# A change to a kernel

A Trainium2 kernel in raw Bass. Each change is traced through the code before it is run; then its result is given, and at the end why.

## The inputs

The reference program's inputs, by name, type and shape:

~~~text
x: float32 [16, 64, 128]
ctx_1024: float32 [16, 64, 128]
fside_Bx1xSxS2_0: float32 [16, 1, 64, 64]
mask_Bx1xSxS2_bf0: bool [16, 1, 64, 64]
L0_xattn_Wq: float32 [128, 128]
L0_xattn_Wo: float32 [128, 128]
L0_xattn_W1: float32 [512, 128]
L0_xattn_b1: float32 [512]
L0_xattn_W2: float32 [128, 512]
L0_xattn_b2: float32 [128]
L0_xattn_g1: float32 [128]
L0_xattn_be1: float32 [128]
L0_xattn_g2: float32 [128]
L0_xattn_be2: float32 [128]
L0_ffn_gate_w: float32 [8, 128]
L0_ffn_gate_b: float32 [8]
L0_ffn_expert_w: float32 [8, 128, 128]
L0_ffn_expert_b: float32 [8, 128]
L1_xattn_Wq: float32 [1024, 128]
L1_xattn_Wk: float32 [1024, 128]
L1_xattn_Wv: float32 [1024, 128]
L1_xattn_Wo: float32 [128, 1024]
L1_ffn_W1: float32 [128, 512]
L1_ffn_b1: float32 [512]
L1_ffn_W2: float32 [512, 128]
L1_ffn_b2: float32 [128]
L1_ffn_ln_gamma: float32 [128]
L1_ffn_ln_beta: float32 [128]
L1_ffn_Wr: float32 [128, 8]
L1_ffn_br: float32 [8]
~~~

## The kernel

This version passes the check below. Parts that the changes do not touch are left out, as marked.

~~~python
from contextlib import ExitStack
import concourse.bass as bass
from concourse import mybir
ALU = mybir.AluOpType
ACT = mybir.ActivationFunctionType
AX = mybir.AxisListType.X
F32 = mybir.dt.float32
BF16 = mybir.dt.bfloat16
I32 = mybir.dt.int32
U8 = mybir.dt.uint8
U16 = mybir.dt.uint16
P = 128
TILES = 8
HALVES = 2
TH = TILES // HALVES
HEADS = 16
BITS = 31
HIGH_BITS = 15
EPS = 1e-5
FAR = -3.0e38
def schedule():
    todo = []
    rounds = iter(range(BITS))
    def do(name, *n):
        todo.append((name, n))
    def count(n=1):
        for _ in range(n):
            r = next(rounds, None)
            if r is not None:
                do("round", r)
    keys = iter(range(HEADS))
    early_keys = iter(range(HEADS - 2))
    def key_products(n, last=False):
        for _ in range(n):
            if not last and next(early_keys, None) is None:
                return
            h = next(keys, None)
            if h is not None:
                do("keys1", h)
    def attention0(g):
        first = g * TH
        for i in range(TH + 2):
            if i < TH:
                do("expand_keys0", first + i)
                if i % 2 == 0:
                    do("values0", (first + i) // 2)
                do("scores0", first + i)
            if 1 <= i <= TH:
                do("transpose_probs0", first + i - 1)
            key_products(2 if g == 0 else 1)
            count()
            if 2 <= i:
                do("attend0", first + i - 2)
        do("project0", g)
    def feed_forward0(g):
        do("norm", "x1", g)
        do("transpose", "x1", g)
        key_products(1)
        count()
        for f in range(0, 4, 2):
            do("up0", g, f)
        do("down0", g)
    def experts(g):
        do("norm", "ffn0", g)
        count()
        do("norm", "experts", g)
        do("transpose", "experts", g)
        do("gate", g)
        for t in range(g * TH, g * TH + TH):
            do("experts", t)
            count()
        do("norm", "attn1", g)
        do("transpose", "attn1", g)
    def attention1(g):
        first = g * TH
        for i in range(TH + 2):
            if i < TH:
                do("scores1", first + i)
                do("values1", first + i)
            if 1 <= i <= TH:
                do("transpose_probs1", first + i - 1)
            count()
            if 2 <= i:
                do("attend1", first + i - 2)
    def mixture(g):
        do("norm", "moe", g)
        do("transpose", "moe", g)
        do("norm", "router", g)
        do("transpose", "router", g)
        do("router", g)
        for e in range(2):
            for f in range(0, 4, 2):
                do("up1", g, e, f)
            do("down1", g, e)
    do("transpose_w0")
    do("transpose_ctx")
    do("project_k0")
    do("norm", "attn0", 0)
    do("norm", "attn0", 1)
    for g in range(HALVES):
        do("transpose", "attn0", g)
        do("project_q0", g)
    do("start_rounds")
    do("weight_T", "wo1")
    for part in range(2):
        do("fold_weights", "qk", part)
    for part in range(2):
        do("fold_weights", "vo", part)
    attention0(0)
    do("weight_T", "ffn0")
    do("weight_T", "experts")
    attention0(1)
    feed_forward0(0)
    feed_forward0(1)
    key_products(HEADS, last=True)
    experts(0)
    experts(1)
    attention1(0)
    attention1(1)
    count(BITS)
    do("end_rounds")
    mixture(0)
    mixture(1)
    return todo
def products(item):
    step, n = item
    return {
        "transpose_w0": [("small", "act")],
        "transpose_ctx": [("big", "act")],
        "project_k0": [("big", "act")],
        "project_q0": [("small", "act")],
        "weight_T": [("big", "act")],
        "fold_weights": [("big", "act")],
        "values0": [("small", "dve")],
        "scores0": [("big", "dve")],
        "transpose_probs0": [("big", "act")],
        "attend0": [("small", "dve")],
        "project0": [("small", "act"), ("small", "dve")],
        "transpose": [("small", "act")],
        "up0": [("big", "act")],
        "down0": [("small", "dve")],
        "gate": [("small", "dve")],
        "experts": [("big", "act")],
        "keys1": [("big", "act")],
        "values1": [("big", "act")] * 2,
        "scores1": [("big", "dve")],
        "transpose_probs1": [("big", "act")],
        "attend1": [("small", "dve")],
        "router": [("small", "dve")],
        "up1": [("big", "act")],
        "down1": [("small", "dve")],
        "round": [("small", "dve")] if step == "round" and n[0] >= 1 else [],
        "end_rounds": [("small", "dve")] * 2,
    }.get(step, [])
class Rings:
    SLOTS = {"big": 3, "small": 2}
    def __init__(self, todo):
        self.slot, self.filled, self.drained, self.before = {}, {}, {}, {}
        order = {"big": [], "small": []}
        drains = {"act": 0, "dve": 0}
        for item in todo:
            for j, (ring, drain) in enumerate(products(item)):
                key, n = (*item, j), len(order[ring])
                self.slot[key] = (ring, n % self.SLOTS[ring])
# ... lines 165 to 169 left out
class Buffers:
    def __init__(self, todo, steps, count):
        users = [item for item in todo if item[0] in steps]
        self.at = {item: n % count for n, item in enumerate(users)}
        self.before = {item: users[n - count] if n >= count else None for n, item in enumerate(users)}
def build(nc, a, out):
    B, S, D = a["x"].shape
    TOK = B * S
    TC = TH * P
    H, HP = HEADS, HEADS // 2
    DK0 = D // H
    DK1 = a["L1_xattn_Wq"].shape[0] // H
    E = a["L0_ffn_gate_w"].shape[0]
    F = a["L0_xattn_W1"].shape[0]
    FC = F // P
    KEYS = a["ctx_1024"].shape[1]
    VW = 2 * DK0 + 2
    SCALE0 = 1.0 / float(D) ** 0.5
    SPARSITY, GAIN = 0.1, 0.8
    sizes = [F * D, F * D, F, D]
    low = [max(1, int(n * SPARSITY / 2)) for n in sizes]
    high = [n - k + 1 for n, k in zip(sizes, low)]
    GROUP = P // 4
    RW, RB = F * D // GROUP, F // GROUP
    BY_DVE = RW // 2
    assert TOK == TILES * P and S == 64 and KEYS == 64 and D == P and DK1 == 64 and F == 4 * P and E == 8
    todo = schedule()
    rings = Rings(todo)
    norms = [n for step, n in todo if step == "norm"]
    work_ring = Buffers(todo, ("scores0", "scores1", "experts"), 3)
    probs_ring = Buffers(todo, ("transpose_probs0", "transpose_probs1"), 2)
    wide_ring = Buffers(todo, ("expand_keys0", "values1"), 2)
    v0_ring = Buffers(todo, ("values0",), 2)
    with ExitStack() as ctx:
        def sb(name, shape, dt=F32):
            return ctx.enter_context(nc.sbuf_tensor(name, shape, dt))
        named = {}
        def sem(name):
            if name not in named:
                named[name] = ctx.enter_context(nc.semaphore(name))
            return named[name]
        xt = sb("xt", [P, TILES, D])
        ctx_tok = sb("ctx_tok", [P, TILES, D])
# ... lines 213 to 233 left out
        wq1, wk1, wv1, wo1 = (raw1[:, i] for i in range(4))
# ... lines 235 to 243 left out
        groups = sb("groups", [P, P])
# ... lines 245 to 262 left out
        keys1 = sb("keys1", [P, H, TOK])
# ... lines 264 to 283 left out
        x1 = expert_w
# ... lines 285 to 305 left out
        big = [ctx.enter_context(nc.psum_tensor(f"big{i}", [P, 2, 512], F32)) for i in range(Rings.SLOTS["big"])]
        small = [ctx.enter_context(nc.psum_tensor(f"small{i}", [P, 512], F32)) for i in range(Rings.SLOTS["small"])]
        def psum(key):
            ring, n = rings.slot[key]
            return big[n] if ring == "big" else small[n]
        def wait_filled(eng, step, n=(), j=0):
            ring, count = rings.filled[(step, n, j)]
            eng.wait_ge(sem(f"{ring}_filled"), count)
        def wait_drained(eng, step, n=(), j=0):
            who, count = rings.drained[(step, n, j)]
            eng.wait_ge(sem(f"{who}_drained"), count)
        def wait_norm(eng, name, g):
            eng.wait_ge(sem("norm_done"), norms.index((name, g)) + 1)
        def wait_work_free(eng, item):
            before = work_ring.before[item]
            if before is not None and before[0] == "experts":
                eng.wait_ge(sem("expert_added"), before[1][0] + 1)
            elif before is not None:
                wait_filled(eng, f"transpose_probs{before[0][-1]}", before[1])
        def wait_wide_free(eng, item):
            before = wide_ring.before[item]
            if before is not None:
                wait_filled(eng, "scores0" if before[0] == "expand_keys0" else "attend1", before[1])
        def work_of(step, t):
            return work[:, work_ring.at[(step, (t,))]]
        def probs_of(layer, t):
            return probs_T[:, probs_ring.at[(f"transpose_probs{layer}", (t,))]]
        for name in ("big_filled", "small_filled", "act_drained", "dve_drained"):
            sem(name)
        tok = lambda ap: ap.rearrange("(t b) s d -> (b s) t d", b=2)
        half_tiles = lambda g: slice(g * TH, g * TH + TH)
        LOADS = [
            ("ctx", ctx_tok[:], tok(a["ctx_1024"])),
# ... lines 339 to 372 left out
        for name, _, _ in LOADS:
            loaded[name] = loaded.get(name, 0) + 16
            sem(f"loaded_{name}")
        def wait_loaded(eng, name):
            eng.wait_ge(sem(f"loaded_{name}"), loaded[name])
        def searched(ranked, r):
            if r < HIGH_BITS:
                return ranked[:].bitcast(U16).rearrange("p (n two) -> p n two", two=2)[:, :, 1]
            return ranked[:]
        block = ctx.enter_context(nc.Block())
        @block.sync
        def _(sp):
# ... lines 385 to 392 left out
            for g in range(HALVES):
                sp.wait_ge(sem("x_done"), TH * (g + 1))
                sp.dma_start(out_tok[:, half_tiles(g)], xt[:, half_tiles(g)]).then_inc(sem("stored"), 16)
            sp.wait_ge(sem("stored"), 16 * HALVES)
        @block.gpsimd
        def _(pool):
# ... lines 399 to 406 left out
            pool.wait_ge(sem("pool_step"), 4)
            nc.gpsimd.affine_select(out=head_mask[:], in_=head_mask[:], compare_op=ALU.is_ge, fill=0.0, base=DK0 - 1,
                                    pattern=[[DK0, H]], channel_multiplier=-1).then_inc(sem("pool_step"), 1)
            pool.wait_ge(sem("pool_step"), 5)
            def by_head(ap):
                return ap.unsqueeze(2).broadcast_to([P, H, KEYS])
            for step, n in todo:
                if step == "norm":
                    tiles, k = half_tiles(n[1]), norms.index(n)
                    pool.wait_ge(sem("var_ready"), k + 1)
                    nc.gpsimd.tensor_tensor(rstd[:, tiles], var_eps[:, tiles], half_exp[:],
                                            ALU.pow).then_inc(sem("rstd_ready"), 1)
                elif step == "expand_keys0":
                    t = n[0]
                    wait_drained(pool, "project_k0")
                    wait_wide_free(pool, (step, n))
                    dst = wide[:, wide_ring.at[(step, n)]].rearrange("p (h k) -> p h k", h=H)
                    nc.gpsimd.tensor_tensor(dst, k0_T[:, t * P:t * P + P].unsqueeze(1).broadcast_to([P, H, P]),
                                            head_mask[:].unsqueeze(2).broadcast_to([P, H, P]),
                                            ALU.mult).then_inc(sem("keys0_expanded"), 1)
                elif step in ("scores0", "scores1"):
                    t, buf = n[0], work_of(step, n[0])
                    pool.wait_ge(sem(f"max{step[-1]}_ready"), t + 1)
                    nc.gpsimd.tensor_tensor(buf, buf, by_head(row_max[:, t]),
                                            ALU.subtract).then_inc(sem(f"shifted{step[-1]}"), 1)
                elif step == "transpose_probs1":
                    t, buf = n[0], work_of("scores1", n[0])
                    pool.wait_ge(sem("inverse1"), t + 1)
                    nc.gpsimd.tensor_tensor(buf, buf, by_head(row_inv[:, t]), ALU.mult).then_inc(sem("probs1"), 1)
        @block.scalar
        def _(act):
            def drain(dst, key, src=None, func=ACT.Copy, last=True, **kw):
                wait_filled(act, *key)
                ins = nc.scalar.activation(dst, psum(key)[:] if src is None else src, func, **kw)
                if last:
                    ins.then_inc(sem("act_drained"), 1)
            def two(ap):
                return ap.rearrange("p (a n) -> p a n", a=2)
            def exponentials(layer, t, buf):
                act.wait_ge(sem(f"shifted{layer}"), t + 1)
                nc.scalar.activation(buf, buf, ACT.Exp).then_inc(sem(f"exp{layer}"), 1)
            for step, n in todo:
                key = (step, n, 0)
                if step == "transpose_w0":
                    ps = psum(key)
                    drain(wq0_T[:], key, ps[:, 0:D], last=False)
                    drain(wo0_T[:], key, ps[:, D:2 * D], last=False)
                    drain(gate_w_T[:], key, ps[:, 2 * D:2 * D + E], last=False)
                    drain(b1_cols[:], key, ps[:, 3 * D:3 * D + 2 * FC])
                elif step == "transpose_ctx":
                    drain(two(ctx_T[:]), key)
                elif step == "project_k0":
                    drain(two(k0_T), key)
                elif step == "project_q0":
                    drain(q0_T[:, n[0] * TC:n[0] * TC + TC], key)
                elif step == "transpose":
                    dst = ctx_T if n[0] == "router" else xn_T
                    drain(dst[:, n[1] * TC:n[1] * TC + TC], key)
                elif step == "weight_T":
                    if n[0] == "ffn0":
                        drain(w1_0T[:], key, psum(key)[:, 0], last=False)
                        drain(w2_0T[:].rearrange("p c d -> p (c d)"), key, psum(key)[:, 1])
                    else:
                        dst = expert_w_T if n[0] == "experts" else wo1_T
                        drain(two(dst[:].rearrange("p e d -> p (e d)")), key)
                elif step == "fold_weights":
                    dst = (qk_w if n[0] == "qk" else vo_w)[:, n[1] * HP:n[1] * HP + HP]
                    drain(dst.rearrange("p (h w) d -> p w h d", w=2), key,
                          psum(key)[:].rearrange("p w (h d) -> p w h d", d=D))
                elif step in ("scores0", "scores1"):
                    exponentials(int(step[-1]), n[0], work_of(step, n[0]))
                elif step in ("transpose_probs0", "transpose_probs1"):
                    layer, before = int(step[-1]), probs_ring.before[(step, n)]
                    if before is not None:
                        wait_filled(act, f"attend{before[0][-1]}", before[1])
                    drain(two(probs_of(layer, n[0]).rearrange("p h q -> p (h q)")), key)
                elif step == "project0":
                    drain(att_T[:], key)
                elif step == "up0":
                    g, f = n
                    wait_drained(act, "fold_weights", ("vo", 1))
                    for j in range(2):
                        drain(hidden[:, g, f + j], key, psum(key)[:, j], ACT.Gelu, last=(j == 1),
                              bias=b1_0[:, f + j:f + j + 1])
                elif step == "keys1":
                    drain(two(keys1[:, n[0]]), key)
                elif step == "gate":
                    act.wait_ge(sem("gate_shifted"), n[0] + 1)
                    w = weights[:, half_tiles(n[0])]
                    nc.scalar.activation(w, w, ACT.Exp).then_inc(sem("gate_exp"), 1)
                elif step == "experts":
                    wait_work_free(act, (step, n))
                    drain(two(work_of(step, n[0]).rearrange("p h k -> p (h k)")), key, func=ACT.Gelu)
                elif step == "values1":
                    wait_wide_free(act, (step, n))
                    for b in range(2):
                        dst = wide[:, wide_ring.at[(step, n)], b * HP * D:(b + 1) * HP * D]
                        drain(two(dst), (step, n, b))
                elif step == "router":
                    act.wait_ge(sem("router_shifted"), n[0] + 1)
                    w = weights[:, half_tiles(n[0])]
                    nc.scalar.activation(w, w, ACT.Exp).then_inc(sem("router_exp"), 1)
                elif step == "up1":
                    g, e, f = n
                    if e == 1:
                        act.wait_ge(sem("bias_perturbed"), 1)
                    if g == 1:
                        wait_filled(act, "down1", (0, e))
                    for j in range(2):
                        drain(hidden[:, e, f + j], key, psum(key)[:, j], ACT.Gelu_apprx_tanh, last=(j == 1),
                              bias=(b1_1 if e == 0 else b1_p)[:, f + j:f + j + 1])
                elif step == "round":
                    r = n[0]
                    act.wait_ge(sem("tried"), r + 1)
                    if r >= 1:
                        wait_filled(act, "round", (r,))
                    keys = searched(ranked_w, r)[:, BY_DVE:RW]
                    nc.scalar.activation(below[:, BY_DVE:RW], keys, ACT.Sign, bias=under_tried[:, 0:1],
                                         accum_out=signs[:, 0:1]).then_inc(sem("signs_ready"), 1)
        @block.vector
        def _(dve):
            V = nc.vector
            steps = [0]
            def step_done(ins):
                steps[0] += 1
                ins.then_inc(sem("dve_step"), 1)
                return steps[0]
            def after(n):
                dve.wait_ge(sem("dve_step"), n)
            def drained(ins):
                ins.then_inc(sem("dve_drained"), 1)
            def across(row, tiles=TH):
                return row[:].unsqueeze(1).broadcast_to([P, tiles, row.shape[-1]])
            def wide8(ap):
                return ap.broadcast_to([P, TH, E])
# ... lines 542 to 567 left out
            def ones_beside_values():
                wait_filled(dve, "fold_weights", ("vo", 1))
                after(step_done(V.memset(v0, 0.0)))
                for h2 in range(2):
                    for i in range(2):
                        at = 2 * DK0 + h2
                        m = step_done(V.memset(v0[64 * h2:64 * h2 + 64, i, :, :, at:at + 1], 1.0))
                after(m)
            def norm(n):
                name, g = n
                tiles = range(g * TH, g * TH + TH)
                half = half_tiles(g)
                src = {"x1": res, "ffn0": res, "router": xn}.get(name, xt)
                gain, shift = {"x1": ("row_g1", "row_be1"), "ffn0": ("row_g2", "row_be2"),
                               "router": ("row_gamma", "row_beta")}.get(name, (None, None))
                dst = xn if gain is None else x1
                if name == "attn0":
                    wait_loaded(dve, "x")
                for t in tiles:
                    m = step_done(V.bn_stats(stats[:, t], src[:, t]))
                after(m)
                for t in tiles:
                    m = step_done(V.bn_aggr(moments[:, t], stats[:, t]))
                after(m)
                V.tensor_scalar(var_eps[:, half], moments[:, half, 1], EPS, None, ALU.add)\
                 .then_inc(sem("var_ready"), 1)
                dve.wait_ge(sem("rstd_ready"), norms.index(n) + 1)
                for t in tiles:
                    ins = V.tensor_scalar(dst[:, t], src[:, t], moments[:, t, 0:1], rstd[:, t:t + 1],
                                          ALU.subtract, ALU.mult)
                    if gain is None and t == tiles[-1]:
                        ins.then_inc(sem("norm_done"), 1)
                    else:
                        m = step_done(ins)
                if gain is not None:
                    after(m)
                    wait_loaded(dve, "rows")
# ... lines 605 to 610 left out
                if name == "ffn0":
                    after(step_done(V.tensor_tensor(xt[:, half], xt[:, half], x1[:, half], ALU.add)))
            def scores(layer, n):
                t, item = n[0], (f"scores{layer}", n)
                key = (*item, 0)
                wait_filled(dve, *key)
                wait_work_free(dve, item)
                added = (mask_add if layer == 0 else fside)[:, t].unsqueeze(1).broadcast_to([P, H, KEYS])
                buf = work_of(*item[:1], t)
                drained(V.scalar_tensor_tensor(out=buf, in0=psum(key)[:].rearrange("p a (h k) -> p (a h) k", k=KEYS),
                                               scalar=SCALE0 if layer == 0 else 1.0, in1=added,
                                               op0=ALU.mult, op1=ALU.add))
                wait_drained(dve, *key)
                V.tensor_reduce(row_max[:, t], buf, AX, ALU.max).then_inc(sem(f"max{layer}_ready"), 1)
            def attend0(n):
                t, key = n[0], ("attend0", n, 0)
                wait_filled(dve, *key)
                if t >= TH:
                    wait_filled(dve, "project0", (0,), 0)
                src = psum(key)[:, 0:HP * 2 * VW].rearrange("p (c b v) -> p c b v", b=2, v=VW)
                for b in range(2):
# ... lines 632 to 645 left out
            def start_rounds():
                wait_loaded(dve, "ranked")
                wait_loaded(dve, "ranked_b2")
                for ranked in (ranked_w, ranked_b):
                    m = step_done(V.tensor_scalar(ranked[:].bitcast(I32), ranked[:].bitcast(I32), 0x7FFFFFFF, None,
                                                  ALU.bitwise_and))
                after(m)
            def bit_of(r):
                top = HIGH_BITS if r < HIGH_BITS else BITS
                return float(1 << (top - 1 - r))
            def keep_or_not(r, key):
                wait_filled(dve, *key)
                drained(V.tensor_tensor(keep_bit[:], psum(key)[:, 0:2], rank[:], ALU.is_le))
                wait_drained(dve, *key)
                after(step_done(V.scalar_tensor_tensor(out=limit[:], in0=keep_bit[:], scalar=bit_of(r), in1=limit[:],
                                                       op0=ALU.mult, op1=ALU.add)))
# ... lines 662 to 674 left out
            def round_(r):
                if r >= 1:
                    keep_or_not(r - 1, ("round", (r,), 0))
                if r == HIGH_BITS:
                    low_keys()
                after(step_done(V.tensor_scalar(tried[:], limit[:], bit_of(r), None, ALU.add)))
                V.tensor_scalar(under_tried[:], tried[:, 0:1], -1.0, 0.5, ALU.mult, ALU.add).then_inc(sem("tried"), 1)
                for j, (ranked, mark, cols) in enumerate(((ranked_w, below, BY_DVE), (ranked_b, below_b, RB))):
                    V.tensor_scalar(mark[:, 0:cols], searched(ranked, r)[:, 0:cols], tried[:, j:j + 1], None,
                                    ALU.is_lt, ALU.add, accum_out=counted[:, j:j + 1]).then_inc(sem("counted"), 1)
            def perturb(src, dst, n, j, w, done):
                lo, hi = limits[:, j, 2 * w:2 * w + 1], limits[:, j, 2 * w + 1:2 * w + 2]
                after(step_done(V.tensor_scalar(size[:, 0:n].bitcast(I32), src.bitcast(I32), 0x7FFFFFFF, None,
                                                ALU.bitwise_and)))
                step_done(V.tensor_scalar(tier[:, 0:n], size[:, 0:n], hi, -2.0, ALU.is_ge, ALU.mult))
                after(step_done(V.tensor_scalar(tier2[:, 0:n], size[:, 0:n], lo, None, ALU.is_le)))
                after(step_done(V.scalar_tensor_tensor(out=tier[:, 0:n], in0=tier[:, 0:n], scalar=1.0,
                                                       in1=tier2[:, 0:n], op0=ALU.add, op1=ALU.min)))
                after(step_done(V.scalar_tensor_tensor(out=tier2[:, 0:n], in0=tier[:, 0:n], scalar=GAIN, in1=src,
                                                       op0=ALU.mult, op1=ALU.mult)))
                V.tensor_tensor(dst, tier2[:, 0:n], src, ALU.add).then_inc(sem(done), 1)
                dve.wait_ge(sem(done), 1)
            def end_rounds():
                keep_or_not(BITS - 1, ("end_rounds", (), 0))
                step_done(V.tensor_copy(limit_bits[:, 0], high_part[:]))
# ... lines 700 to 716 left out
                perturb(rows["row_y0"][:], rows["row_y1"][:], D, 1, 1, "row_perturbed")
            def gate(g):
                half = half_tiles(g)
                wait_drained(dve, "transpose", ("experts", g))
                own = slice(g * B // 2, (g + 1) * B // 2)
                after(step_done(V.tensor_reduce(pooled_T[:, own],
                                                xn_T[:, g * TC:g * TC + TC].rearrange("p (b s) -> p b s", s=S),
                                                AX, ALU.add)))
                V.tensor_copy(xn[:, half].rearrange("p t (b s) -> p (t b) s", b=2),
                              pooled_T[:, own].unsqueeze(2).broadcast_to([P, B // 2, S])).then_inc(sem("pooled"), 1)
                key = ("gate", (g,), 0)
                wait_filled(dve, *key)
                wait_loaded(dve, "rows")
                drained(V.scalar_tensor_tensor(out=logits[:, half],
                                               in0=psum(key)[:, 0:TH * E].rearrange("p (t e) -> p t e", e=E),
                                               scalar=1.0 / S, in1=across(row_gate_b), op0=ALU.mult, op1=ALU.add))
                wait_drained(dve, *key)
                for t in range(g * TH, g * TH + TH):
                    m = step_done(V.max(best[:, t], logits[:, t]))
                after(m)
                V.tensor_tensor(weights[:, half], logits[:, half], wide8(best[:, half, 0:1]), ALU.subtract)\
                 .then_inc(sem("gate_shifted"), 1)
                m = step_done(V.tensor_tensor(kept[:, half], logits[:, half], wide8(best[:, half, 1:2]), ALU.is_ge))
                dve.wait_ge(sem("gate_exp"), g + 1)
                after(m)
                after(step_done(V.tensor_tensor(weights[:, half], weights[:, half], kept[:, half], ALU.mult)))
                after(step_done(V.tensor_reduce(total[:, half], weights[:, half], AX, ALU.add)))
                after(step_done(V.reciprocal(total[:, half], total[:, half])))
                after(step_done(V.tensor_tensor(gates[:, half], weights[:, half],
                                                wide8(total[:, half].unsqueeze(2)), ALU.mult)))
            def router(g):
                half = half_tiles(g)
                key = ("router", (g,), 0)
# ... lines 750 to 763 left out
            for step, n in todo:
# ... lines 765 to 781 left out
                elif step == "values0":
                    before = v0_ring.before[(step, n)]
                    wait_filled(dve, *key)
                    if before is not None:
                        wait_filled(dve, "attend0", (2 * before[1][0] + 1,))
                    dst = v0[:, v0_ring.at[(step, n)], :, :, 0:2 * DK0]
                    src = psum(key)[:].rearrange("p (b c v) -> p b c v", b=4, c=HP)
# ... lines 789 to 794 left out
                elif step == "attend0":
                    attend0(n)
                elif step == "project0":
                    half = half_tiles(n[0])
                    wait_filled(dve, step, n, 1)
                    drained(V.tensor_tensor(res[:, half], psum((step, n, 1))[:].rearrange("p (t d) -> p t d", t=TH),
                                            xn[:, half], ALU.add))
                    wait_drained(dve, step, n, 1)
                elif step == "down0":
                    half = half_tiles(n[0])
                    wait_filled(dve, *key)
                    drained(V.tensor_tensor(res[:, half], psum(key)[:].rearrange("p (t d) -> p t d", t=TH),
                                            x1[:, half], ALU.add))
                    wait_drained(dve, *key)
                    after(step_done(V.tensor_tensor(res[:, half], res[:, half], across(rows["row_b2"]), ALU.add)))
                elif step == "gate":
                    gate(n[0])
                elif step == "experts":
                    t = n[0]
                    wait_drained(dve, *key)
                    out_e = work_of(step, t).rearrange("p h k -> p (h k)").rearrange("p (e d) -> p e d", e=E)
                    for e in range(E):
                        ins = V.scalar_tensor_tensor(out=xt[:, t], in0=out_e[:, e], scalar=gates[:, t, e:e + 1],
                                                     in1=xt[:, t], op0=ALU.mult, op1=ALU.add)
                        if e < E - 1:
                            after(step_done(ins))
                        else:
                            ins.then_inc(sem("expert_added"), 1)
                    dve.wait_ge(sem("expert_added"), t + 1)
                elif step == "transpose_probs1":
                    t = n[0]
                    dve.wait_ge(sem("exp1"), t + 1)
                    after(step_done(V.tensor_reduce(row_sum[:, t], work_of("scores1", t), AX, ALU.add)))
                    V.reciprocal(row_inv[:, t], row_sum[:, t]).then_inc(sem("inverse1"), 1)
                elif step == "attend1":
                    t = n[0]
                    wait_filled(dve, *key)
                    drained(V.tensor_tensor(xt[:, t], psum(key)[:, 0:D], xt[:, t], ALU.add))
                    wait_drained(dve, *key)
                elif step == "start_rounds":
                    start_rounds()
                elif step == "round":
                    round_(n[0])
                elif step == "end_rounds":
                    end_rounds()
                elif step == "router":
                    router(n[0])
                elif step == "down1":
                    g, e = n
                    half = half_tiles(g)
# ... lines 845 to 858 left out
        def _(pe):
            def begin(key):
                if rings.before[key] is not None:
                    wait_drained(pe, *rings.before[key])
                return psum(key)
            def end(key, ins):
                ins.then_inc(sem(f"{rings.slot[key][0]}_filled"), 1)
            def flat(ps):
                return ps[:].rearrange("p a n -> p (a n)")
            def transposes(key, sources):
                ps = begin(key)
                dst = flat(ps) if rings.slot[key][0] == "big" else ps[:]
                for j, src in enumerate(sources):
                    rows_in = src.shape[0]
                    ins = nc.tensor.transpose(dst[:, j * P:j * P + rows_in], src, ident[0:rows_in, 0:rows_in])
                end(key, ins)
            def count(r, key):
                ps = begin(key)
                pe.wait_ge(sem("counted"), 2 * (r + 1))
                pe.wait_ge(sem("signs_ready"), r + 1)
                nc.tensor.matmul(ps[:, 0:2], groups[:], counted[:], start=True, stop=False)
                end(key, nc.tensor.matmul(ps[:, 0:1], minus_half[:], signs[:], start=False, stop=True))
            for step, n in todo:
# ... lines 882 to 901 left out
                elif step == "project_q0":
                    g = n[0]
                    ps = begin(key)
                    wait_drained(pe, "transpose", ("attn0", g))
                    end(key, nc.tensor.matmul(ps[:], wq0_T[:], xn_T[:, g * TC:g * TC + TC], start=True, stop=True))
                elif step == "weight_T":
# ... lines 908 to 917 left out
                elif step == "fold_weights":
                    ps = begin(key)
                    if n[0] == "vo":
                        wait_loaded(pe, "w1_v")
                        wait_drained(pe, "weight_T", ("wo1",))
                    left, right = (wk1, wq1) if n[0] == "qk" else (wv1, wo1_T)
                    for j in range(HP):
# ... lines 925 to 937 left out
                elif step in ("scores0", "scores1"):
                    t = n[0]
                    ps = begin(key)
                    if step == "scores0":
                        wait_drained(pe, "project_q0", (t // TH,))
                        pe.wait_ge(sem("keys0_expanded"), t + 1)
                        queries, first = q0_T, 0
                        by_head = wide[:, wide_ring.at[("expand_keys0", n)]].rearrange("p (h k) -> p h k", h=H)
                    else:
                        wait_drained(pe, "transpose", ("attn1", t // TH))
                        wait_drained(pe, "keys1", (H - 1,))
                        queries, first = xn_T, t * P
                        by_head = keys1
# ... lines 951 to 958 left out
                elif step in ("transpose_probs0", "transpose_probs1"):
                    t = n[0]
                    pe.wait_ge(sem("exp0" if step == "transpose_probs0" else "probs1"), t + 1)
                    probs = work_of("scores" + step[-1], t)
                    transposes(key, [probs[:, 2 * h:2 * h + 2].rearrange("p h k -> p (h k)") for h in range(HP)])
                elif step == "attend0":
                    t = n[0]
                    ps = begin(key)
                    wait_drained(pe, "transpose_probs0", n)
                    wait_drained(pe, "values0", (t // 2,))
                    values = v0[:, v0_ring.at[("values0", (t // 2,))], 2 * (t % 2):2 * (t % 2) + 2]
                    for h in range(HP):
# ... lines 971 to 973 left out
                elif step == "project0":
                    wait_drained(pe, "attend0", (n[0] * TH + TH - 1,))
                    transposes(key, [att[:, j] for j in range(TH)])
                    key = (step, n, 1)
# ... lines 978 to 983 left out
                elif step == "up0":
                    g, f = n
                    ps = begin(key)
                    wait_drained(pe, "transpose", ("x1", g))
                    wait_drained(pe, "weight_T", ("ffn0",))
                    for j in range(2):
                        ins = nc.tensor.matmul(ps[:, j], w1_0T[:, (f + j) * P:(f + j + 1) * P],
                                               xn_T[:, g * TC:g * TC + TC], start=True, stop=True)
                    end(key, ins)
                elif step in ("down0", "down1"):
                    ps = begin(key)
                    if step == "down0":
                        wait_drained(pe, "up0", (n[0], FC - 2))
                        layer, w = hidden[:, n[0]], w2_0T
                    else:
                        wait_drained(pe, "up1", (*n, FC - 2))
                        if n[1] == 1:
                            pe.wait_ge(sem("w2_perturbed"), 1)
# ... lines 1002 to 1007 left out
                elif step == "keys1":
                    ps = begin(key)
                    wait_drained(pe, "fold_weights", ("qk", n[0] // HP))
                    for g in range(HALVES):
                        ins = nc.tensor.matmul(ps[:, g], qk_w[:, n[0]], ctx_T[:, g * TC:g * TC + TC],
# ... lines 1013 to 1032 left out
                elif step == "values1":
                    t = n[0]
                    wait_drained(pe, "fold_weights", ("vo", 1))
                    for b in range(2):
                        key = (step, n, b)
# ... lines 1038 to 1045 left out
                elif step == "attend1":
                    t = n[0]
                    ps = begin(key)
                    wait_drained(pe, "transpose_probs1", n)
                    wait_drained(pe, "values1", n, 1)
                    values = wide[:, wide_ring.at[("values1", n)]].rearrange("p (b h d) -> p b h d", b=2, h=HP)
                    for h in range(HP):
# ... lines 1053 to 1056 left out
                elif step == "router":
                    ps = begin(key)
                    wait_drained(pe, "transpose", ("router", n[0]))
                    wait_loaded(pe, "ffn1")
                    for j in range(TH):
# ... lines 1062 to 1074 left out
                elif step == "up1":
                    g, e, f = n
                    ps = begin(key)
                    wait_drained(pe, "transpose", ("moe", g))
                    if e == 1:
                        pe.wait_ge(sem("w1_perturbed"), 1)
# ... lines 1081 to 1085 left out
_INS = ['x', 'ctx_1024', 'fside_Bx1xSxS2_0', 'mask_Bx1xSxS2_bf0', 'L0_xattn_Wq', 'L0_xattn_Wo', 'L0_xattn_W1',
# ... lines 1087 to 1090 left out
def kernel(**inputs):
# ... lines 1092 to 1097 left out
    for name in _INS:
        a = _np.ascontiguousarray(inputs[name])
        arrays[f"in_{name}_dram"] = a
        args[name] = nc.dram_tensor(f"in_{name}_dram", a.shape, _mybir.dt.from_np(a.dtype), kind="ExternalInput").ap()
    shape = inputs["x"].shape
    out = nc.dram_tensor("out_0_dram", shape, _mybir.dt.float32, kind="ExternalOutput").ap()
# ... lines 1104 to 1107 left out
~~~

## The check

Each version is built for the chip and then run in the instruction-level simulator with its race detector on. The run must end, and the outputs must be finite and agree with the reference within bounds. A version can fail by a data race, a semaphore race, a deadlock, NaN or inf, wrong values, a read of memory that it has not written, or a refusal by the build. The simulator fills memory that was never written with NaN and refuses most reads of bytes that still belong to an earlier tile.

## Change 1, to the kernel above

~~~diff
--- before.py
+++ after.py
@@ -18,109 +18,92 @@
 HIGH_BITS = 15
 EPS = 1e-5
 FAR = -3.0e38
+def merged(first, second):
+    out, taken = [], 0
+    if len(second) > len(first):
+        first, second = second, first
+    for i, group in enumerate(first):
+        out += group
+        upto = (i + 1) * len(second) // len(first)
+        for other in second[taken:upto]:
+            out += other
+        taken = upto
+    return out
 def schedule():
-    todo = []
     rounds = iter(range(BITS))
-    def do(name, *n):
-        todo.append((name, n))
-    def count(n=1):
-        for _ in range(n):
-            r = next(rounds, None)
-            if r is not None:
-                do("round", r)
     keys = iter(range(HEADS))
-    early_keys = iter(range(HEADS - 2))
-    def key_products(n, last=False):
-        for _ in range(n):
-            if not last and next(early_keys, None) is None:
-                return
-            h = next(keys, None)
-            if h is not None:
-                do("keys1", h)
-    def attention0(g):
-        first = g * TH
-        for i in range(TH + 2):
-            if i < TH:
-                do("expand_keys0", first + i)
-                if i % 2 == 0:
-                    do("values0", (first + i) // 2)
-                do("scores0", first + i)
-            if 1 <= i <= TH:
-                do("transpose_probs0", first + i - 1)
-            key_products(2 if g == 0 else 1)
-            count()
-            if 2 <= i:
-                do("attend0", first + i - 2)
-        do("project0", g)
-    def feed_forward0(g):
-        do("norm", "x1", g)
-        do("transpose", "x1", g)
-        key_products(1)
-        count()
-        for f in range(0, 4, 2):
-            do("up0", g, f)
-        do("down0", g)
+    def count():
+        r = next(rounds, None)
+        if r is None:
+            return []
+        return ([("sign", (r - 1,))] if r else []) + [("round", (r,))]
+    def key_product(last=False):
+        nonlocal keys
+        h = next(keys, None)
+        if h is not None and h >= HEADS - 2 and not last:
+            keys = iter(range(h, HEADS))
+            return []
+        return [] if h is None else [("keys1", (h,))]
+    def attention(layer, g, fillers):
+        tiles = range(g * TH, g * TH + TH)
+        groups = []
+        for i in range(TH + 3):
+            group = []
+            on = lambda lag: tiles[i - lag] if 0 <= i - lag < TH else None
+            if layer == 0 and on(0) is not None and i % 2 == 0:
+                group.append(("values0", (on(0) // 2,)))
+            if on(0) is not None:
+                group += [(f"scores{layer}", (on(0),)), (f"shift{layer}", (on(0),))]
+            if layer == 0 and i + 1 < TH:
+                group.append(("expand_keys0", (tiles[i + 1],)))
+            if on(1) is not None:
+                group += [(f"exp{layer}", (on(1),))]
+                if layer == 1:
+                    group += [("sums1", (on(1),)), ("scale1", (on(1),))]
+            if layer == 1 and on(1) is not None:
+                group.append(("values1", (on(1),)))
+            if on(2) is not None:
+                group.append((f"transpose_probs{layer}", (on(2),)))
+            for _ in range(fillers):
+                group += key_product()
+            if on(3) is not None:
+                group.append((f"attend{layer}", (on(3),)))
+            groups.append(group + count())
+        if layer == 0:
+            groups = [[("expand_keys0", (tiles[0],))]] + groups
+        return groups
+    def feed_forward(g):
+        return [[("project0", (g,))], [("norm", ("x1", g))] + count(), [("transpose", ("x1", g))], [("up0", (g, 0))],
+                [("up0", (g, 2))], [("down0", (g,))] + count(), [("norm", ("ffn0", g))], [("norm", ("experts", g))],
+                [("transpose", ("experts", g))], [("gate", (g,))] + count()]
     def experts(g):
-        do("norm", "ffn0", g)
-        count()
-        do("norm", "experts", g)
-        do("transpose", "experts", g)
-        do("gate", g)
-        for t in range(g * TH, g * TH + TH):
-            do("experts", t)
-            count()
-        do("norm", "attn1", g)
-        do("transpose", "attn1", g)
-    def attention1(g):
-        first = g * TH
-        for i in range(TH + 2):
-            if i < TH:
-                do("scores1", first + i)
-                do("values1", first + i)
-            if 1 <= i <= TH:
-                do("transpose_probs1", first + i - 1)
-            count()
-            if 2 <= i:
-                do("attend1", first + i - 2)
+        tiles = range(g * TH, g * TH + TH)
+        return [[("experts", (t,))] + count() for t in tiles] + [[("norm", ("attn1", g))],
+                                                                 [("transpose", ("attn1", g))]]
     def mixture(g):
-        do("norm", "moe", g)
-        do("transpose", "moe", g)
-        do("norm", "router", g)
-        do("transpose", "router", g)
-        do("router", g)
-        for e in range(2):
-            for f in range(0, 4, 2):
-                do("up1", g, e, f)
-            do("down1", g, e)
-    do("transpose_w0")
-    do("transpose_ctx")
-    do("project_k0")
-    do("norm", "attn0", 0)
-    do("norm", "attn0", 1)
-    for g in range(HALVES):
-        do("transpose", "attn0", g)
-        do("project_q0", g)
-    do("start_rounds")
-    do("weight_T", "wo1")
-    for part in range(2):
-        do("fold_weights", "qk", part)
-    for part in range(2):
-        do("fold_weights", "vo", part)
-    attention0(0)
-    do("weight_T", "ffn0")
-    do("weight_T", "experts")
-    attention0(1)
-    feed_forward0(0)
-    feed_forward0(1)
-    key_products(HEADS, last=True)
-    experts(0)
-    experts(1)
-    attention1(0)
-    attention1(1)
-    count(BITS)
-    do("end_rounds")
-    mixture(0)
-    mixture(1)
+        groups = [[("norm", ("moe", g))], [("transpose", ("moe", g))], [("norm", ("router", g))],
+                  [("transpose", ("router", g))], [("up1", (g, 0, 0))], [("router", (g,))], [("up1", (g, 0, 2))]]
+        return groups + [[("up1", (g, 1, 0))], [("down1", (g, 0))], [("up1", (g, 1, 2))], [("down1", (g, 1))]]
+    todo = [("transpose_w0", ()), ("transpose_ctx", ()), ("project_k0", ()), ("norm", ("attn0", 0)),
+            ("transpose", ("attn0", 0)), ("project_q0", (0,)), ("norm", ("attn0", 1)),
+            ("transpose", ("attn0", 1)), ("project_q0", (1,)), ("weight_T", ("wo1",))]
+    todo += [("fold_weights", (which, part)) for which in ("qk", "vo") for part in range(2)]
+    todo += [("start_rounds", ())]
+    todo += sum(attention(0, 0, 2), [])
+    todo += [("weight_T", ("ffn0",)), ("weight_T", ("experts",))]
+    todo += merged(attention(0, 1, 1), feed_forward(0))
+    for _ in range(HEADS):
+        todo += key_product(last=True)
+    todo += merged(experts(0), feed_forward(1))
+    todo += merged(attention(1, 0, 0), experts(1))
+    late = attention(1, 1, 0)
+    left = count()
+    while left:
+        todo += left
+        left = count()
+    todo += [("sign", (BITS - 1,)), ("end_rounds", ())]
+    todo += merged(late, mixture(0))
+    todo += sum(mixture(1), [])
     return todo
 def products(item):
     step, n = item
@@ -424,12 +407,12 @@
                     nc.gpsimd.tensor_tensor(dst, k0_T[:, t * P:t * P + P].unsqueeze(1).broadcast_to([P, H, P]),
                                             head_mask[:].unsqueeze(2).broadcast_to([P, H, P]),
                                             ALU.mult).then_inc(sem("keys0_expanded"), 1)
-                elif step in ("scores0", "scores1"):
-                    t, buf = n[0], work_of(step, n[0])
+                elif step in ("shift0", "shift1"):
+                    t, buf = n[0], work_of("scores" + step[-1], n[0])
                     pool.wait_ge(sem(f"max{step[-1]}_ready"), t + 1)
                     nc.gpsimd.tensor_tensor(buf, buf, by_head(row_max[:, t]),
                                             ALU.subtract).then_inc(sem(f"shifted{step[-1]}"), 1)
-                elif step == "transpose_probs1":
+                elif step == "scale1":
                     t, buf = n[0], work_of("scores1", n[0])
                     pool.wait_ge(sem("inverse1"), t + 1)
                     nc.gpsimd.tensor_tensor(buf, buf, by_head(row_inv[:, t]), ALU.mult).then_inc(sem("probs1"), 1)
@@ -473,8 +456,8 @@
                     dst = (qk_w if n[0] == "qk" else vo_w)[:, n[1] * HP:n[1] * HP + HP]
                     drain(dst.rearrange("p (h w) d -> p w h d", w=2), key,
                           psum(key)[:].rearrange("p w (h d) -> p w h d", d=D))
-                elif step in ("scores0", "scores1"):
-                    exponentials(int(step[-1]), n[0], work_of(step, n[0]))
+                elif step in ("exp0", "exp1"):
+                    exponentials(int(step[-1]), n[0], work_of("scores" + step[-1], n[0]))
                 elif step in ("transpose_probs0", "transpose_probs1"):
                     layer, before = int(step[-1]), probs_ring.before[(step, n)]
                     if before is not None:
@@ -515,7 +498,7 @@
                     for j in range(2):
                         drain(hidden[:, e, f + j], key, psum(key)[:, j], ACT.Gelu_apprx_tanh, last=(j == 1),
                               bias=(b1_1 if e == 0 else b1_p)[:, f + j:f + j + 1])
-                elif step == "round":
+                elif step == "sign":
                     r = n[0]
                     act.wait_ge(sem("tried"), r + 1)
                     if r >= 1:
@@ -583,6 +566,8 @@
                 dst = xn if gain is None else x1
                 if name == "attn0":
                     wait_loaded(dve, "x")
+                if name == "x1":
+                    wait_filled(dve, "weight_T", ("experts",))
                 for t in tiles:
                     m = step_done(V.bn_stats(stats[:, t], src[:, t]))
                 after(m)
@@ -821,7 +806,7 @@
                         else:
                             ins.then_inc(sem("expert_added"), 1)
                     dve.wait_ge(sem("expert_added"), t + 1)
-                elif step == "transpose_probs1":
+                elif step == "sums1":
                     t = n[0]
                     dve.wait_ge(sem("exp1"), t + 1)
                     after(step_done(V.tensor_reduce(row_sum[:, t], work_of("scores1", t), AX, ALU.add)))
~~~

### Trace

1. The diff, hunk by hunk.
 - `merged` and the new `schedule()` reorder all work. Attention becomes four-lag groups, `feed_forward`, `experts` and `mixture` are lists, and some of these are interleaved. This moves the users of the PSUM rings `big` (3 slots) and `small` (2), and of `work_ring` (3), `probs_ring` (2), `wide_ring` (2) and `v0_ring` (2).
 - Pool: `shift0/1` and `scale1` become their own steps (`shifted*`, `probs1`).
 - ACT: `exp0/1` and `sign` become their own steps (`exp*`, `signs_ready`).
 - DVE `norm`: a wait on `weight_T experts` filled before norm `x1`.
 - DVE: `sums1` replaces the `transpose_probs1` branch (`inverse1`).

2. `products()` is unchanged, so the new names `shift`, `exp`, `sums1`, `scale1` and `sign` fall to `[]` and take no PSUM. `round` with n>=1 still takes a small slot. The `Buffers` step names also survive: `scores0`, `scores1`, `experts`, `transpose_probs*`, `expand_keys0`, `values1`, `values0`. Ring positions therefore follow the new todo order.

3. Added DVE wait: `x1 = expert_w`, so norm `x1` writes bytes that PE reads in `weight_T experts`. In todo that weight_T stands before `merged(attention(0, 1, 1), feed_forward(0))`, so PE reaches it without norm x1, and its reads are over before the x1 writes. It closes.

4. Rounds: does `sign` keep its order? `count()` emits `sign(r-1)` and then `round(r)`. ACT `sign(r-1)` waits `tried >= r`, which DVE raises in round r-1. DVE `round_(r)` first waits for the PE product of `("round", (r,))`, and PE `count` waits `signs_ready >= r+1` for its own argument. The sign precedes that product on ACT and needs nothing later. At the end `("sign", (BITS - 1,))` precedes `end_rounds`. The index passed to PE `count` is on unprinted lines; nothing here turns on it.

5. Key products: `key_product` stops at h=14 by setting `keys = iter(range(14, 16))`. The later loop with `last=True` hands out 14 and 15. All sixteen keys are made before `scores1`.

6. Layer 0, work ring. In `attention(0, 0, 2)` scores0(t) is in group t and transpose_probs0(t) in group t+2. scores0(3) reuses the buffer of scores0(0), in group 3, so the transpose of tile 0 was issued in group 2. The lag fits three buffers as long as nothing else uses `work`. In the merge with `feed_forward(0)` no `experts` step is present, so it still fits.
 `wide_ring`: expand_keys0(t+1) stands after scores0(t) and waits for scores0(t-1), which is earlier. `probs_ring`: transpose_probs0(t+2) stands in group t+4, after attend0(t) in group t+3. Both close.

7. `merged(experts(0), feed_forward(1))`: feed_forward has 10 groups, experts 6. Users of `work` are experts 0..3 only. experts(0) follows scores0(5), whose transpose is long issued; experts(3) follows experts(0). No cycle here.

8. `merged(attention(1, 0, 0), experts(1))`. Attention has TH+3 = 7 groups, experts(1) has 4+2 = 6. `upto` runs 6//7=0, 12//7=1, 18//7=2, 3, 4, 5, 6. The order begins: A0, A1, experts(4), A2, experts(5), A3, experts(6), ... The `work` users in order are scores1(0), scores1(1), experts(4), scores1(2), experts(5), scores1(3). Now the extra user shortens the distance: scores1(2) is three after scores1(0), so `work_ring.before` for scores1(2) is scores1(0).

9. Question: is transpose_probs1(0) before scores1(2) in todo? Group A2 (i=2) is built as `scores1(2)`, `shift1(2)`, then for on(1) `exp1(1)`, `sums1(1)`, `scale1(1)`, `values1(1)`, then for on(2) `transpose_probs1(0)`. It comes after. DVE at scores1(2) runs `wait_filled(dve, *key)` and then `wait_work_free(dve, item)`, which does `wait_filled(eng, f"transpose_probs{before[0][-1]}", before[1])`, that is, transpose_probs1(0) filled by PE.

10. Can PE still reach that fill while DVE stands? PE may run ahead of DVE, so the order alone does not make a cycle; the PSUM slots decide. The `big` products around this point are scores1(1), values1(0)x2 from A1, experts(4), then in A2 scores1(2), values1(1) part 0, values1(1) part 1, transpose_probs1(0). `experts` counts one big product, `values1` two; rounds use `small`. The slot is `n % self.SLOTS[ring]` with 3 slots, so transpose_probs1(0), three after scores1(2), gets the same slot.

11. PE's `transposes(key, ...)` starts with `begin(key)`, which does `wait_drained(pe, *rings.before[key])`. The assignment of `before` in `Rings.__init__` is partly left out. The printed slot rule makes scores1(2) the previous holder of that slot, and a `begin` that protects the slot has to wait for its drain. That drain is the DVE `drained(V.scalar_tensor_tensor(out=buf, ...))` of scores1(2), which stands behind the wait of step 9.

12. The circle is: DVE scores1(2) drain waits for `big_filled` of transpose_probs1(0); PE transpose_probs1(0) waits for `dve_drained` of scores1(2). Could a later increment satisfy either count? `big_filled` is raised only by PE, in order, and PE stands at that `begin`. `dve_drained` is raised only by DVE, which stands too. No other engine adds to either, so nothing releases them.

13. Could something upstream avoid it? scores1(2) filling itself needs only values1(0)'s slot, drained by ACT after its exp1(0), whose input DVE and Pool made in A0. The circle is reached on every schedule.

14. Remaining places, briefly. In A3, ACT values1(2) waits for attend1(0), which PE issues later in that group; PE would need scores1(3)'s slot before it, and scores1(3) waits for scores1(1)'s or experts' predecessors similarly: its work predecessor is scores1(1), with transpose_probs1(1) later in A3, the same shape again. `mixture` puts up1(g,0,0) before router; the router internals are partly left out.

15. Weighing: the layer-0 changes close on waits in todo order. The interleaving of `experts(1)` with `attention(1, 0, 0)` makes three `work` buffers too few for a two-group lag, and the three-slot `big` ring turns that into a mutual wait between DVE and PE at scores1(2). It is certain rather than schedule-dependent, and no earlier fault was found in the printed lines. The forecast is a deadlock.

Verdict before the run: it deadlocks (chance of passing: 4 in 100).

### Result

The version deadlocked.

~~~text
DeadlockException: Deadlock detected!
simulate(): machine quiescent with 12 timeline(s) still parked — deadlock:
  Core 0: DVE waits for PE, PE waits for DVE.
  Core 0: DVE is stuck at I-846 (TensorTensor, kernel.py:643): small_filled (Sem101) is 19 and must be >= 20. PE I-2148 (Matmult, kernel.py:865) would add 1, but comes 2 instructions after I-2146, where PE is stuck; 61 more instructions would add to it.
  Core 0: PE is stuck at I-2146 (EventSemaphore, just before kernel.py:864): counted (Sem147) is 14 and must be >= 28. DVE I-853 (TensorScalarPtr, kernel.py:668) would add 1, but comes 4 instructions after I-846, where DVE is stuck; 47 more instructions would add to it.
  Core 0: PL is stuck at I-142 (TensorTensor, kernel.py:413): max0_ready (Sem128) is 4 and must be >= 5. DVE I-862 (TensorReduce, kernel.py:609) would add 1, but comes 10 instructions after I-846, where DVE is stuck; 3 more
~~~

## Trying a fix

PE stands in `count`, `counted` 14 of 28, so r is 13; DVE stands in `keep_or_not`, `small_filled` 19 of 20. Fourteen means rounds 0 to 6 are done. `attention(0, 1, 1)` draws 7 to 13 before `feed_forward(0)` draws 14 to 16, but `merged` puts the latter's `norm` group first, so round 14 precedes 7. Step 4 missed this. The message is cut inside the Pool line. Repair: number rounds and signs after merging, which cures every merge. Steps 8 to 12 foresee a second circle: `scores1(2)` needs `transpose_probs1(0)`, placed later; `experts(5)` and `experts(6)` likewise need later transposes. Here layer 1 is to transpose one group earlier, and attend one earlier so that the two `probs_ring` and `wide_ring` buffers are free; the overlap with `experts(1)` stays.

~~~diff
--- before.py
+++ after.py
@@ -63,10 +63,10 @@
             if layer == 1 and on(1) is not None:
                 group.append(("values1", (on(1),)))
-            if on(2) is not None:
-                group.append((f"transpose_probs{layer}", (on(2),)))
+            if on(2 - layer) is not None:
+                group.append((f"transpose_probs{layer}", (on(2 - layer),)))
             for _ in range(fillers):
                 group += key_product()
-            if on(3) is not None:
-                group.append((f"attend{layer}", (on(3),)))
+            if on(3 - layer) is not None:
+                group.append((f"attend{layer}", (on(3 - layer),)))
             groups.append(group + count())
         if layer == 0:
@@ -105,4 +105,8 @@
     todo += merged(late, mixture(0))
     todo += sum(mixture(1), [])
+    for name in ("round", "sign"):
+        places = [i for i, item in enumerate(todo) if item[0] == name]
+        for r, i in enumerate(places):
+            todo[i] = (name, (r,))
     return todo
 def products(item):
~~~

The 31 rounds are all drawn before `late`, so renumbering yields 0 to 30 in order, each sign directly before the next round. Layer 1 then has every printed buffer wait pointing backwards: `scores1(2)` after `transpose_probs1(0)`, `experts(5)` after `transpose_probs1(1)`, `values1(2)` after `attend1(0)`. The remaining risk is shared storage on left-out lines, since `end_rounds` and the feed-forward steps now run beside attention; a race there was hidden by the deadlock. Passing is more likely than not. Chance of passing: 66 in 100.

The patched version passed the check.

The run confirms the renumbering together with the earlier layer 1 lags; neither hunk ran alone, so the second circle is unproven, and the version was not run on a chip. The patch cures the fault and keeps all merges. It gives up one group of lag in layer 1 for transposes and attends. The forecast's "each sign directly before the next round" misses sign 30, which stands before `end_rounds`. Its "a race there was hidden by the deadlock" is not borne out: the patched version passed with the race detector on.

## Why change 1 failed

The rule: a number drawn from a shared iterator gives the order in which the lists are built, and `merged` keeps that order only within each list, not between the two. Before the change, `do("round", r)` appended each round to `todo` as it was drawn, so the two orders were one. The rule comes from the code and the message. A chip would hang too: the Trainium skill's page on debugging hangs names unsatisfiable semaphore waits as a cause.

The trace in hindsight. Right outcome, wrong cause: steps 8 to 12 decided it, on a later circle.

Step 4 is false at "needs nothing later": sign 13 waits `tried` 14, while rounds 0 to 6 give 7. It also left the PE index open; the message's 28 settles it as 13.

Step 13, "reached on every schedule", is false: the run stops at round 14.

Step 14, "its work predecessor is scores1(1)", is false: three users back from scores1(3) is experts(4).

Step 15's "no earlier fault" falls with step 4, and so does its claim that the layer-0 changes close. Step 7's "No cycle here" is false too: `experts(0)` is built first and takes rounds 17 to 20, `feed_forward(1)` takes 21 to 23, and their merge puts round 21 ahead of round 17, the same fault again.

The circle of steps 8 to 12 looks likely, but no run reached it, and it rests on the left-out `Rings.__init__`. The patched version lacks it: transpose_probs1(0) now stands in the group before scores1(2).

To carry over. When a schedule is built as lists that draw numbers from a shared iterator and are then merged, write out the merged order of those numbers and check that each step still follows the ones whose semaphore counts it needs.
